# A change to a kernel

A Trainium2 kernel in Tile for eight cores. Each change is traced through the code before it is run; then its result is given, and at the end why.

## The inputs

From the reference program:

~~~python
kernel_name = 'mk_xattn_ffn_d1_seqx_r2_58cb96'
~~~

The reference program's inputs, by name, type and shape, before any split over the cores:

~~~text
x: bfloat16 [2, 2048, 512]
ctx_768: bfloat16 [2, 77, 384]
L0_xattn_Wq: bfloat16 [512, 512]
L0_xattn_bq: bfloat16 [512]
L0_xattn_Wk: bfloat16 [384, 512]
L0_xattn_bk: bfloat16 [512]
L0_xattn_Wv: bfloat16 [384, 512]
L0_xattn_bv: bfloat16 [512]
L0_xattn_Wo: bfloat16 [512, 512]
L0_xattn_bo: bfloat16 [512]
L0_ffn_U1: bfloat16 [512, 128]
L0_ffn_V1: bfloat16 [128, 2048]
L0_ffn_b1: bfloat16 [2048]
L0_ffn_U2: bfloat16 [2048, 128]
L0_ffn_V2: bfloat16 [128, 512]
L0_ffn_b2: bfloat16 [512]
~~~

## The kernel

This version passes the check below.

~~~python
import concourse.tile as tile
import concourse.bass as bass
from concourse import mybir
from concourse.libnrt import PhysicalAddress, logical_to_physical_core_id
from concourse.kernels.custom_comms.operand import get_peer_info
BF = mybir.dt.bfloat16
F32 = mybir.dt.float32
ACT = mybir.ActivationFunctionType
OP = mybir.AluOpType
ENG = mybir.EngineType
NT = 4
H, D, NKV = 16, 32, 77
C, CKV, R, FF = 512, 384, 128, 2048
SCALE = D ** -0.5
def input_shard_spec():
    return {
        "x": ("core_a", ("core_b", "hbm"), None),
        "ctx_768": ("core_a", None, None),
    }
def kernel(tc, ins, outs):
    nc = tc.nc
    out = outs[0][:, :, :].flatten_outer_dims()
    x_d = ins["x"][:, :, :].flatten_outer_dims()
    ctx_d = ins["ctx_768"][:, :, :].flatten_outer_dims()
    W = {k: ins["L0_xattn_" + k] for k in ("Wq", "bq", "Wk", "bk", "Wv", "bv", "Wo", "bo")}
    W.update({k: ins["L0_ffn_" + k] for k in ("U1", "V1", "b1", "U2", "V2", "b2")})
    with (
        tc.sbuf_pool(name="const", bufs=1) as cp,
        tc.sbuf_pool(name="work", bufs=2) as wp,
        tc.psum_pool(name="ps", bufs=2) as ps_s,
        tc.psum_pool(name="pm", bufs=4) as ps_m,
    ):
        recv = [cp.tile([128, 8, C], BF, name=f"recv{t}") for t in range(NT)]
        osb = [cp.tile([128, C], BF, name=f"osb{t}") for t in range(NT)]
        with tc.collective(replica_groups=[list(range(8))],
                           shared_outs=[recv[t][:] for t in range(NT)], sems=NT) as cc:
            body(tc, nc, cp, wp, ps_s, ps_m, x_d, ctx_d, W, osb)
            send(tc, nc, cc, recv, osb, out)
def send(tc, nc, cc, recv, osb, out):
    for arm in tc.SwitchCoreId([ENG.Pool, ENG.SP], n=512):
        rank = arm.logical % 8
        dst = PhysicalAddress.from_phys(
            logical_to_physical_core_id(arm.logical - rank, arm.node_id_4), node_id=arm.node_id_4)
        if rank == 0:
            cc.wait_entry_barrier(synchronizes=[recv[0][:]])
            for t in range(NT):
                nc.sync.dma_start(out=out[t * 128:(t + 1) * 128, :], in_=osb[t][:])
                cc.wait_inc(cc.sems[t], 16 * 3 + 8 * 4, acquire=[recv[t][:]])
                nc.sync.dma_start(
                    out=out.rearrange("(r t p) c -> t p r c", r=8, p=128)[t, :, 1:8, :],
                    in_=recv[t][:, 1:8, :])
        else:
            info = get_peer_info(arm.pa, dst)
            for t in range(NT):
                cc.remote_dma(recv[t][:, rank, :], osb[t][:], remote_sem=cc.sems[t],
                              pid=dst.pnc, routing_id=dst.rid, dma_engine_mask=info.peer_dma_mask)
def body(tc, nc, cp, wp, ps_s, ps_m, x_d, ctx_d, W, osb):
    x = [cp.tile([128, C], BF, name=f"x{t}") for t in range(NT)]
    ctx = cp.tile([NKV, CKV], BF, name="ctx")
    wk = cp.tile([128, 3, C], BF, name="wk")
    wv = cp.tile([128, 3, C], BF, name="wv")
    wq = cp.tile([128, 4, C], BF, name="wq")
    wo = cp.tile([128, 4, C], BF, name="wo")
    u1 = cp.tile([128, 4, R], BF, name="u1")
    v1 = cp.tile([128, FF], BF, name="v1")
    u2 = cp.tile([128, 16, R], BF, name="u2")
    v2 = cp.tile([128, C], BF, name="v2")
    brow = cp.tile([24, 128], BF, name="brow")
    bvb = cp.tile([NKV, C], BF, name="bvb")
    bob = cp.tile([128, C], BF, name="bob")
    b2b = cp.tile([128, C], BF, name="b2b")
    zero = cp.tile([128, 512], BF, name="zero")
    nc.vector.memset(zero[:], 0.0)
    def kxc(w):
        return W[w][:, :].rearrange("(k p) c -> p k c", p=128)
    nc.sync.dma_start(out=x[0][:], in_=x_d[0:128, :])
    nc.scalar.dma_start(out=ctx[:], in_=ctx_d)
    nc.sync.dma_start(out=wq[:], in_=kxc("Wq"))
    nc.scalar.dma_start(out=brow[0:4, :], in_=W["bq"][:].rearrange("(r c) -> r c", c=128))
    nc.scalar.dma_start(out=brow[4:8, :], in_=W["bk"][:].rearrange("(r c) -> r c", c=128))
    nc.scalar.dma_start(out=brow[8:24, :], in_=W["b1"][:].rearrange("(r c) -> r c", c=128))
    nc.sync.dma_start(out=x[1][:], in_=x_d[128:256, :])
    nc.sync.dma_start(out=wk[:], in_=kxc("Wk"))
    nc.sync.dma_start(out=x[2][:], in_=x_d[256:384, :])
    nc.sync.dma_start(out=x[3][:], in_=x_d[384:512, :])
    nc.sync.dma_start(out=wv[:], in_=kxc("Wv"))
    nc.sync.dma_start(out=bvb[:], in_=W["bv"][:].partition_broadcast(NKV))
    nc.sync.dma_start(out=bob[:], in_=W["bo"][:].partition_broadcast(128))
    nc.sync.dma_start(out=wo[:], in_=kxc("Wo"))
    nc.sync.dma_start(out=u1[:], in_=kxc("U1"))
    nc.sync.dma_start(out=v1[:], in_=W["V1"][:, :])
    nc.sync.dma_start(out=u2[:], in_=kxc("U2"))
    nc.sync.dma_start(out=v2[:], in_=W["V2"][:, :])
    nc.sync.dma_start(out=b2b[:], in_=W["b2"][:].partition_broadcast(128))
    ident = cp.tile([128, 128], BF, name="ident")
    nc.gpsimd.memset(ident[:], 0.0)
    nc.gpsimd.affine_select(out=ident[:], in_=ident[:], compare_op=OP.not_equal, fill=1.0, base=0,
                            pattern=[[-1, 128]], channel_multiplier=1)
    mhalf = cp.tile([128, 1], F32, name="mhalf")
    nc.gpsimd.memset(mhalf[:], -0.5)
    onec = cp.tile([128, 128], BF, name="onec")
    nc.gpsimd.memset(onec[:], 1.0 / C)
    vaug = cp.tile([NKV, H, D + 1], BF, name="vaug")
    nc.gpsimd.memset(vaug[:, :, D:D + 1], 1.0)
    warm = cp.tile([128, 1], F32, name="warm")
    nc.scalar.activation(warm[:], zero[:, 0:1], ACT.Exp)
    def mm_tile(shape, dt=F32):
        return ps_m.tile(shape, dt, name="mm", tag="mm")
    def s_tile(shape):
        return ps_s.tile(shape, F32, name="s", tag="s")
    def warmup(n):
        pz = s_tile([128, 2, 512])
        for _ in range(n):
            nc.tensor.matmul(pz[:, 0, :], zero[:, 0:128], zero[:], start=True, stop=True)
    def small(name, n=1):
        return wp.tile([128, n], F32, name=name, tag=name, bufs=8)
    def stats(src):
        st, mv, ve, rs = small("st", 6), small("mv", 2), small("ve"), small("rs")
        nc.vector.bn_stats(st[:], src)
        nc.vector.bn_aggr(mv[:], st[:])
        nc.gpsimd.tensor_scalar_add(ve[:], mv[:, 1:2], 1e-5)
        nc.gpsimd.tensor_tensor(rs[:], ve[:], mhalf[:], OP.pow)
        return mv, rs
    def transpose4(src):
        pt = mm_tile([128, 4, 128], BF)
        for k in range(4):
            nc.tensor.transpose(pt[:, k, :], src[:, k * 128:(k + 1) * 128], ident[:])
        return pt
    S = [dict() for _ in range(NT)]
    def sb(t, name, shape, dt=BF):
        S[t][name] = cp.tile(shape, dt, name=f"{name}{t}")
        return S[t][name]
    def a_stats(t):
        S[t]["ln"] = stats(x[t][:])
    def a_norm(t, eng):
        mv, rs = S[t]["ln"]
        xn = sb(t, "xn", [128, C])
        eng.tensor_scalar(xn[:], x[t][:], mv[:, 0:1], rs[:], OP.subtract, OP.mult)
    def a_tr(t):
        pt = transpose4(S[t]["xn"])
        xT = sb(t, "xT", [128, 4, 128])
        if t == 0:
            nc.vector.tensor_copy(xT[:], pt[:])
        else:
            nc.scalar.copy(xT[:], pt[:])
    def res_add(t):
        xb = sb(t, "xb", [128, C], F32)
        nc.gpsimd.tensor_tensor(xb[:], x[t][:], bob[:], OP.add)
    def c_tr():
        pt = mm_tile([128, 3, 128], BF)
        for k in range(3):
            nc.tensor.transpose(pt[:, k, 0:NKV], ctx[:, k * 128:(k + 1) * 128], ident[0:NKV, 0:NKV])
        nc.vector.tensor_copy(ctxT[:], pt[:, :, 0:NKV])
        pb = mm_tile([128, 24], BF)
        nc.tensor.transpose(pb[:], brow[:], ident[0:24, 0:24])
        nc.vector.tensor_copy(bcol[:], pb[:])
    def k_proj():
        pk = mm_tile([128, 4, NKV])
        for m in range(4):
            for k in range(3):
                nc.tensor.matmul(pk[:, m, :], wk[:, k, m * 128:(m + 1) * 128], ctxT[:, k, :],
                                 start=(k == 0), stop=(k == 2))
        nc.vector.tensor_tensor(kT[:], pk[:], bcol[:, 4:8].unsqueeze(2).to_broadcast([128, 4, NKV]), OP.add)
    def v_proj():
        pv = mm_tile([128, C])
        for k in range(3):
            nc.tensor.matmul(pv[0:NKV, :], ctxT[:, k, :], wv[:, k, :], start=(k == 0), stop=(k == 2))
        nc.vector.tensor_tensor(vaug[:, :, 0:D], pv[0:NKV, :].rearrange("p (h d) -> p h d", d=D),
                                bvb[:].rearrange("p (h d) -> p h d", d=D), OP.add)
    def u1_center():
        pc = mm_tile([128, R])
        for k in range(4):
            nc.tensor.matmul(pc[:], onec[:], u1[:, k, :], start=(k == 0), stop=(k == 3))
        nc.vector.tensor_tensor(u1c[:], u1[:], pc[:].unsqueeze(1).to_broadcast([128, 4, R]), OP.subtract)
    def q_proj(t):
        pq = mm_tile([128, 4, 128])
        xT = S[t]["xT"]
        for m in range(4):
            for k in range(4):
                nc.tensor.matmul(pq[:, m, :], wq[:, k, m * 128:(m + 1) * 128], xT[:, k, :],
                                 start=(k == 0), stop=(k == 3))
        qT = sb(t, "qT", [128, 4, 128])
        nc.vector.tensor_tensor(qT[:], pq[:], bcol[:, 0:4].unsqueeze(2).to_broadcast([128, 4, 128]), OP.add)
    def scores(t):
        qT = S[t]["qT"]
        pT = sb(t, "pT", [NKV, 2, 2, 4, 128])
        ss = [s_tile([128, 2, 4, 128]) for _ in range(2)]
        for m in range(4):
            for j in range(4):
                nc.tensor.matmul(ss[j // 2][0:NKV, j % 2, m, :], kT[32 * j:32 * j + 32, m, :],
                                 qT[32 * j:32 * j + 32, m, :], start=True, stop=True)
        for i in range(2):
            nc.scalar.activation(pT[:, i], ss[i][0:NKV], ACT.Exp, scale=SCALE)
    def attn_v(t):
        pT = S[t]["pT"]
        on = sb(t, "on", [128, 2, 8, D])
        for b in range(2):
            o = mm_tile([128, 8, D + 1])
            for hh in range(8):
                h = b * 8 + hh
                m, j = h // 4, h % 4
                nc.tensor.matmul(o[:, hh, :], pT[:, j // 2, j % 2, m, :], vaug[:, h, :], start=True, stop=True)
            rd = rdall[:, t, b].unsqueeze(2)
            nc.vector.reciprocal(rd, o[:, :, D:D + 1])
            nc.vector.tensor_tensor(on[:, b], o[:, :, 0:D], rd.to_broadcast([128, 8, D]), OP.mult)
    def o_tr(t):
        pt = transpose4(S[t]["on"][:].rearrange("p b h d -> p (b h d)"))
        oT = sb(t, "oT", [128, 4, 128])
        nc.vector.tensor_copy(oT[:], pt[:])
    def o_proj(t):
        oT = S[t]["oT"]
        pw = mm_tile([128, C])
        for k in range(4):
            nc.tensor.matmul(pw[:], oT[:, k, :], wo[:, k, :], start=(k == 0), stop=(k == 3))
        x1 = sb(t, "x1", [128, C])
        nc.vector.tensor_tensor(x1[:], pw[:], S[t]["xb"][:], OP.add)
        S[t]["rs"] = stats(x1[:])[1]
        x1b = sb(t, "x1b", [128, C], F32)
        nc.gpsimd.tensor_tensor(x1b[:], x1[:], b2b[:], OP.add)
    def p_tr(t):
        pt = transpose4(S[t]["x1"])
        x1T = sb(t, "x1T", [128, 4, 128])
        nc.scalar.copy(x1T[:], pt[:])
    def p_proj(t):
        x1T = S[t]["x1T"]
        pp = mm_tile([128, R])
        for k in range(4):
            nc.tensor.matmul(pp[:], x1T[:, k, :], u1c[:, k, :], start=(k == 0), stop=(k == 3))
        p = sb(t, "p", [128, R])
        nc.vector.tensor_scalar(p[:], pp[:], S[t]["rs"][:], None, OP.mult)
    def p_fin(t):
        pt = mm_tile([128, 128], BF)
        nc.tensor.transpose(pt[:], S[t]["p"][:], ident[:])
        nc.vector.tensor_copy(p1[t // 2][:, (t % 2) * 128:(t % 2) * 128 + 128], pt[:])
    TG = 256
    p1 = [cp.tile([R, TG], BF, name=f"p1{g}") for g in range(2)]
    hf = [cp.tile([128, 16, TG], BF, name=f"hf{g}") for g in range(2)]
    q2 = [cp.tile([R, TG], BF, name=f"q2{g}") for g in range(2)]
    pq2 = {}
    def ffn_up(g, c):
        s = s_tile([128, 4, TG])
        for f in range(4):
            nc.tensor.matmul(s[:, f, :], v1[:, (4 * c + f) * 128:(4 * c + f + 1) * 128], p1[g][:],
                             start=True, stop=True)
        for f in range(4):
            ff = 4 * c + f
            nc.scalar.activation(hf[g][:, ff, :], s[:, f, :], ACT.Gelu_apprx_tanh, bias=bcol[:, 8 + ff:9 + ff])
    def ffn_down(g, c):
        if c == 0:
            pq2[g] = mm_tile([128, TG])
        for f in range(4 * c, 4 * c + 4):
            nc.tensor.matmul(pq2[g][:], u2[:, f, :], hf[g][:, f, :], start=(f == 0), stop=(f == 15))
        if c == 3:
            nc.vector.tensor_copy(q2[g][:], pq2[g][:])
    def ffn_out(t):
        py = mm_tile([128, C])
        nc.tensor.matmul(py[:], q2[t // 2][:, (t % 2) * 128:(t % 2) * 128 + 128], v2[:], start=True, stop=True)
        nc.vector.tensor_tensor(osb[t][:], py[:], S[t]["x1b"][:], OP.add)
    ctxT = cp.tile([128, 3, NKV], BF, name="ctxT")
    bcol = cp.tile([128, 24], F32, name="bcol")
    kT = cp.tile([128, 4, NKV], BF, name="kT")
    u1c = cp.tile([128, 4, R], BF, name="u1c")
    rdall = cp.tile([128, NT, 2, 8], F32, name="rdall")
    with tc.manual_schedule(engines={ENG.PE, ENG.Activation, ENG.DVE, ENG.Pool}):
        warmup(10)
        a_stats(0)
        a_norm(0, nc.vector)
        c_tr()
        a_tr(0)
        a_stats(1)
        a_norm(1, nc.vector)
        q_proj(0)
        k_proj()
        a_tr(1)
        a_stats(2)
        a_norm(2, nc.gpsimd)
        scores(0)
        q_proj(1)
        a_stats(3)
        a_norm(3, nc.vector)
        v_proj()
        scores(1)
        a_tr(2)
        res_add(0)
        q_proj(2)
        attn_v(0)
        a_tr(3)
        scores(2)
        o_tr(0)
        q_proj(3)
        attn_v(1)
        res_add(1)
        u1_center()
        o_proj(0)
        scores(3)
        o_tr(1)
        p_tr(0)
        res_add(2)
        o_proj(1)
        attn_v(2)
        p_proj(0)
        p_tr(1)
        res_add(3)
        o_tr(2)
        p_fin(0)
        o_proj(2)
        p_proj(1)
        attn_v(3)
        p_fin(1)
        ffn_up(0, 0)
        o_tr(3)
        p_tr(2)
        ffn_up(0, 1)
        o_proj(3)
        p_proj(2)
        ffn_down(0, 0)
        ffn_up(0, 2)
        p_tr(3)
        p_fin(2)
        ffn_down(0, 1)
        ffn_up(0, 3)
        p_proj(3)
        ffn_down(0, 2)
        p_fin(3)
        ffn_up(1, 0)
        ffn_down(0, 3)
        ffn_up(1, 1)
        ffn_out(0)
        ffn_down(1, 0)
        ffn_out(1)
        ffn_up(1, 2)
        ffn_down(1, 1)
        ffn_up(1, 3)
        ffn_down(1, 2)
        ffn_down(1, 3)
        ffn_out(2)
        ffn_out(3)
~~~

## The check

Each version is built for the chip and then run in the instruction-level simulator with its race detector on. The run must end, and the outputs must be finite and agree with the reference within bounds. A version can fail by a data race, a semaphore race, a deadlock, NaN or inf, wrong values, a read of memory that it has not written, or a refusal by the build. The simulator fills memory that was never written with NaN and refuses most reads of bytes that still belong to an earlier tile. Tile gives a tile its slot at its first write; tiles of one tag take their slots in the order in which the code first writes them, while other ready work may be reordered; a deadlock over slots is found when the kernel is built.

## Change 1, to the kernel above

~~~diff
--- before.py
+++ after.py
@@ -12,6 +12,7 @@
 H, D, NKV = 16, 32, 77
 C, CKV, R, FF = 512, 384, 128, 2048
 SCALE = D ** -0.5
+CLAMP = 1e4
 def input_shard_spec():
     return {
         "x": ("core_a", ("core_b", "hbm"), None),
@@ -100,6 +101,8 @@
     nc.gpsimd.memset(mhalf[:], -0.5)
     onec = cp.tile([128, 128], BF, name="onec")
     nc.gpsimd.memset(onec[:], 1.0 / C)
+    ones = cp.tile([128, 1], BF, name="ones")
+    nc.gpsimd.memset(ones[:], 1.0)
     vaug = cp.tile([NKV, H, D + 1], BF, name="vaug")
     nc.gpsimd.memset(vaug[:, :, D:D + 1], 1.0)
     warm = cp.tile([128, 1], F32, name="warm")
@@ -128,7 +131,8 @@
         return pt
     S = [dict() for _ in range(NT)]
     def sb(t, name, shape, dt=BF):
-        S[t][name] = cp.tile(shape, dt, name=f"{name}{t}")
+        if name not in S[t]:
+            S[t][name] = cp.tile(shape, dt, name=f"{name}{t}")
         return S[t][name]
     def a_stats(t):
         S[t]["ln"] = stats(x[t][:])
@@ -232,6 +236,41 @@
         pt = mm_tile([128, 128], BF)
         nc.tensor.transpose(pt[:], S[t]["p"][:], ident[:])
         nc.vector.tensor_copy(p1[t // 2][:, (t % 2) * 128:(t % 2) * 128 + 128], pt[:])
+    def guard():
+        rd = rdall[:].rearrange("p t b h -> p (t b h)")
+        cl = cp.tile([128, NT * H], F32, name="cl")
+        ok = cp.tile([128, NT * H], BF, name="ok")
+        cnt = cp.tile([1, 1], mybir.dt.int32, name="cnt")
+        nc.vector.tensor_scalar(cl[:], rd, 1e-30, 1e30, OP.max, OP.min)
+        nc.vector.tensor_tensor(ok[:], cl[:], rd, OP.is_equal)
+        pc = mm_tile([1, NT * H])
+        nc.tensor.matmul(pc[:], ones[:], ok[:], start=True, stop=True)
+        with nc.allow_low_precision(reason="a count of at most 8192"):
+            nc.vector.tensor_reduce(cnt[:], pc[:], mybir.AxisListType.X, OP.add)
+        return nc.values_load(cnt[:], engines=[ENG.PE, ENG.Activation, ENG.DVE, ENG.Pool],
+                              min_val=0, max_val=128 * NT * H)
+    def slow_scores(t):
+        qT, pT = S[t]["qT"], S[t]["pT"]
+        ss = [s_tile([128, 2, 512]) for _ in range(2)]
+        for m in range(4):
+            for j in range(4):
+                nc.tensor.matmul(ss[j // 2][:, j % 2, m * NKV:(m + 1) * NKV], qT[32 * j:32 * j + 32, m, :],
+                                 kT[32 * j:32 * j + 32, m, :], start=True, stop=True)
+        for i in range(2):
+            sv = ss[i][:, :, 0:4 * NKV].rearrange("p j (m k) -> p j m k", k=NKV)
+            sc = wp.tile([128, 2, 4, NKV], F32, name="sc", tag="sc")
+            mx = wp.tile([128, 2, 4], F32, name="mx", tag="mx")
+            pe = wp.tile([128, 2, 4, NKV], BF, name="pe", tag="pe")
+            nc.vector.tensor_scalar(sc[:], sv, SCALE, CLAMP, OP.mult, OP.min)
+            nc.vector.tensor_scalar_max(sc[:], sc[:], -CLAMP)
+            nc.vector.tensor_reduce(mx[:], sc[:], mybir.AxisListType.X, OP.max)
+            nc.vector.tensor_tensor(sc[:], sc[:], mx[:].unsqueeze(3).to_broadcast([128, 2, 4, NKV]), OP.subtract)
+            nc.scalar.activation(pe[:], sc[:], ACT.Exp)
+            for jj in range(2):
+                pt = mm_tile([128, 4, 128], BF)
+                for m in range(4):
+                    nc.tensor.transpose(pt[0:NKV, m, :], pe[:, jj, m, :], ident[:])
+                nc.vector.tensor_copy(pT[:, i, jj], pt[0:NKV])
     TG = 256
     p1 = [cp.tile([R, TG], BF, name=f"p1{g}") for g in range(2)]
     hf = [cp.tile([128, 16, TG], BF, name=f"hf{g}") for g in range(2)]
@@ -307,6 +346,18 @@
         p_proj(1)
         attn_v(3)
         p_fin(1)
+        okc = guard()
+        with tc.If(okc < 128 * NT * H, preferred_fallthrough_block=False):
+            for t in range(NT):
+                slow_scores(t)
+                attn_v(t)
+                if t < 3:
+                    o_tr(t)
+                    o_proj(t)
+                if t < 2:
+                    p_tr(t)
+                    p_proj(t)
+                    p_fin(t)
         ffn_up(0, 0)
         o_tr(3)
         p_tr(2)
~~~

### Trace

1. The hunks in order.
 - `CLAMP = 1e4` is a Python constant.
 - `ones` is a new const tile, [128,1] bf16, set by a Pool memset.
 - `sb` now reuses `S[t][name]` when it is present, so later calls write the same const tile.
 - `guard()` adds `cl`, `ok` and `cnt` (const pool), one `mm` tile [1,64], a reduction and a `values_load` on four engines.
 - `slow_scores(t)` adds two `s` tiles, work tags `sc`, `mx` and `pe`, and `mm` tiles for transposes.
 - The schedule gains `guard()` and a `tc.If` after `p_fin(1)`. Its body calls `slow_scores`, `attn_v`, `o_tr`, `o_proj`, `p_tr`, `p_proj` and `p_fin` again.

2. Who writes the bytes the guard reads? `rdall[:, t, b]` is written by `nc.vector.reciprocal(rd, o[:, :, D:D + 1])` in `attn_v(t)` for b = 0, 1 on 128 partitions. `attn_v(0)`, `(1)`, `(2)` and `(3)` all precede `guard()` in the listing, so all 4*2*8 = 64 columns are written. `ones` is memset at the top, before the matmul that uses it. This closes.

3. Does the count come out at the threshold? `cl` is the clamp of rd to [1e-30, 1e30]. A softmax reciprocal of 77 exponentials of ordinary scores lies well inside, so `is_equal` gives 1.0 everywhere, exact in bf16. The matmul has K=128, M=1, N=64, and each column sums to 128. The reduction over 64 columns gives 8192, exact in fp32 and stored as int32. The test is `okc < 128 * NT * H` = 128*4*16 = 8192, so 8192 < 8192 is false. On the drawn inputs the branch is not taken and the body does not execute.

4. Operand legality in the guard. `tensor_tensor` reads two SBUF tensors, both starting at partition 0. The reduction reads PSUM fp32 on VectorE and writes SBUF int32, under `allow_low_precision`. `pc` is 64*4 = 256 bytes, inside one bank. The output of the matmul is on partition 0. Nothing here breaks a printed rule.

5. Are the `slow_scores` operands and banks legal for the build? Each `ss` tile is [128,2,512] fp32, 4 KiB, two banks, as the `s` tag already is. j = 0..3 use rows 32j, so four row tiles; they write `ss[j // 2][:, j % 2, ...]`, one bank each. The Trainium skill's PSUM page warns that two row tiles may not write one bank at once; here each row tile has its own bank. Columns m*77..(m+1)*77 end at 308, under 512. Each is a single matmul with start set, so a cleared bit costs nothing. `pe` [128,77] transposes to [77,128] bf16, four of which take 1 KiB. The `mm` tag has four slots and no accumulator is held there: `pq2[0]` is first made in `ffn_down(0, 0)`, later. Slots of `s` are free once their exps are read. No cycle appears.

6. Space: `sc` is 2*4*77*4 = 2464 bytes, `pe` 1232, `mx` 32, each twice, about 7.5 KB in all; `recv` is 32 KiB, the per-t tiles about 61 KiB, weights and the rest well under 80 KiB. The sum stays far below 208 KiB.

7. What does repeating the stages do to the names in `S`? Names made through `sb` (`on`, `oT`, `x1`, `x1b`, `x1T`, `p`) now return the same tile, so with the branch not taken the earlier contents remain. For t = 2, `x1` and `x1b` still hold what `o_proj(2)` wrote before the guard. That reuse covers those names.

8. Is there a name in `S` that bypasses `sb`? `o_proj` has `S[t]["rs"] = stats(x1[:])[1]`, and `stats` makes new tiles through `small`, `wp.tile(..., tag=name, bufs=8)`. The body runs `o_proj(t)` for `t < 3`, so while the code is traced S[0], S[1] and S[2] each have "rs" rebound to a tile whose only writer, `nc.gpsimd.tensor_tensor(rs[:], ve[:], mhalf[:], OP.pow)`, lies inside the If. The Python runs whichever way the branch goes at run time.

9. Which of those is read after the If? `p_proj(0)` and `p_proj(1)` appear before the guard and again inside the body (`t < 2`), not later. `p_proj(2)` is called only after the If, following `o_proj(3)`. It executes `nc.vector.tensor_scalar(p[:], pp[:], S[t]["rs"][:], None, OP.mult)` with t = 2, so it reads the branch's tile. `o_proj(3)` rebinds only S[3].

10. What bytes lie there? Writes under tag `rs`, in order: `a_stats(0..3)` are numbers 1 to 4, `o_proj(0)`, `(1)`, `(2)` are 5 to 7, the branch's are 8, 9, 10, and `o_proj(3)` is 11. With 8 slots, number 8 takes an untouched slot and numbers 9 and 10 take released ones; in rotation number 10 takes the slot of number 2, the rs of `a_stats(1)`, already consumed by `a_norm(1, nc.vector)`. With the body skipped, number 10 is never written, and its slot still holds the earlier tile's 4 bytes per partition. Should allocation pick the untouched slot for it, the bytes would be unwritten instead. Either way the read has no valid writer. The good value, number 7, is no longer named by anything.

11. Could an order or a wait save it? The fault is not one of order: the producing instruction does not run on this path, and no instruction outside the If writes that tile. The value would scale p for rows of t = 2 by layer-normalisation statistics of another tile, finite but wrong, yet the simulator refuses such a read before any output is compared.

12. Weighing: guard arithmetic, bank layout, slots and space close. The certain fault is the read of `S[2]["rs"]` in `p_proj(2)` after a skipped branch, on every schedule. The forecast is a refused read of a tile not written, with wrong values as the fallback if the stale bytes were accepted.

Verdict before the run: it reads memory that it has not written, or goes out of bounds (chance of passing: 4 in 100).

### Result

The version read memory that it had not written, or went out of bounds.

~~~text
concourse.bass_interp.WorkerFailure: Worker process crashed during simulation: 1 (exit code 1), 2 (exit code 1), 3 (exit code 1), 4 (exit code 1), 5 (exit code 1), 6 (exit code 1), 7 (exit code 1), 8 (exit code 1)
Worker 1 raised RuntimeError: Attempt to read data for sbuf tensor rs_1010 (id: 146) accessed memory that's potentially conflicting with
- rs_222 (line 119, id: 58)
(The other workers' errors are in this exception's `raised`, and on stderr.)
~~~

## Trying a fix

Steps 8 to 10 found this fault: the refused rs_1010 is S[2]["rs"] as the skipped branch rebound it, read in p_proj(2). The message's rs_222, with line 119 and id 58, is the slot's earlier owner, likely the rs of a_stats(1). Both passes of o_proj(2) need one tile.

~~~diff
--- before.py
+++ after.py
@@ -118,6 +118,8 @@
     def small(name, n=1):
         return wp.tile([128, n], F32, name=name, tag=name, bufs=8)
-    def stats(src):
-        st, mv, ve, rs = small("st", 6), small("mv", 2), small("ve"), small("rs")
+    def stats(src, rs=None):
+        st, mv, ve = small("st", 6), small("mv", 2), small("ve")
+        if rs is None:
+            rs = small("rs")
         nc.vector.bn_stats(st[:], src)
         nc.vector.bn_aggr(mv[:], st[:])
@@ -219,5 +221,5 @@
         x1 = sb(t, "x1", [128, C])
         nc.vector.tensor_tensor(x1[:], pw[:], S[t]["xb"][:], OP.add)
-        S[t]["rs"] = stats(x1[:])[1]
+        stats(x1[:], sb(t, "rs", [128, 1], F32))
         x1b = sb(t, "x1b", [128, C], F32)
         nc.gpsimd.tensor_tensor(x1b[:], x1[:], b2b[:], OP.add)
~~~

o_proj(2) before the guard fills the const tile of S[2]["rs"], and the branch, if taken, rewrites that same tile, so p_proj(2) reads valid bytes either way. Four const tiles of 4 bytes per partition hardly change the space. The other names in S that cross the If already go through sb, and S[t]["ln"] is used up before it. A second fault in the branch's waits or slots could still show, but none is visible. Chance of passing: 88 in 100.

The patched version passed the check.

The run confirms that one lasting tile for `S[t]["rs"]` removes the refused read; the patched version was not run on a chip. It cures the fault and gives up no part of the change, at the price of four small const tiles. With the body skipped, as step 3 counts, the run says nothing of the values on the slow path. `S[t]["ln"]` still bypasses `sb`, harmlessly while `a_norm` is called only before the If.

## Why change 1 failed

The rule is the check's stated refusal of bytes that still belong to an earlier tile: a tile read after a `tc.If` needs a writer on the path that skips the body. Before change 1 no branch stood between `o_proj(2)` and `p_proj(2)`, so the `OP.pow` instruction that fills the statistic always ran.

The trace in hindsight. Steps 8 and 9 decided it, and both hold. Step 5 is loose: the `s` tiles of `slow_scores` are read by the first `tensor_scalar`, not by an exp, and their slots are freed after it. Step 10 rests on an assumed rotation; the message shows a reused slot, which rules out the untouched one, but it does not say which call made `rs_222`. Nor does it name the reader: `p_proj(2)` follows by elimination, as the only read outside the If of an `rs` tile written inside it. The result also agrees with step 3: had the body run, `rs_1010` would have been written.

To carry over. When a helper that stores a tile in a Python dictionary is called again inside a `tc.If`, check each entry it rebinds for a later read outside the If. The tile named there must have a writer on the path that skips the body.
